# A change to a kernel

A Trainium2 kernel in Tile for eight cores. Each change is traced through the code before it is run; then its result is given, and at the end why.

## The inputs

From the reference program:

~~~python
kernel_name = 'mk_seq_postln_d1_jaxref_r8_45a0e1'
~~~

The reference program's inputs, by name, type and shape, before any split over the cores:

~~~text
L0_attn_x: bfloat16 [2, 1024, 128]
L0_attn_w_qkv: bfloat16 [128, 384]
L0_attn_q_scale: bfloat16 [8]
L0_attn_k_scale: bfloat16 [8]
L0_attn_w_proj: bfloat16 [128, 128]
L0_attn_b_proj: bfloat16 [128]
L0_ffn_w1_w: bfloat16 [512, 128]
L0_ffn_w1_s: bfloat16 [512]
L0_ffn_w2_w: bfloat16 [512, 128]
L0_ffn_w2_s: bfloat16 [512]
L0_ffn_h1_w: bfloat16 [512, 512]
L0_ffn_h1_s: bfloat16 [512]
L0_ffn_h2_w: bfloat16 [512, 512]
L0_ffn_h2_s: bfloat16 [512]
L0_ffn_w3_w: bfloat16 [128, 512]
L0_ffn_w3_s: bfloat16 [128]
~~~

## The kernel

This version passes the check below.

~~~python
from contextlib import ExitStack
import numpy as np
import ml_dtypes
import concourse.bass as bass
from concourse import mybir
BF = mybir.dt.bfloat16
F32 = mybir.dt.float32
ACT = mybir.ActivationFunctionType
ALU = mybir.AluOpType
ET = mybir.EngineType
N = 1024
C = 128
G8 = [list(range(8))]
SAFE = 15.0
LNEXP = "natural_log_exp_and_others"
def input_shard_spec():
    return {"L0_attn_x": ("core_a", ("core_b", "hbm"), None)}
def _consts():
    bf = ml_dtypes.bfloat16
    p = np.arange(128)
    freqs = 1.0 / 1250 ** (np.arange(4, dtype=np.float32) / 4)
    cols = np.arange(N)
    blk, r = cols // 256, cols % 256
    tok = blk * 256 + 2 * (r % 128) + r // 128
    ang = np.outer(freqs[p % 4], tok.astype(np.float32)).astype(np.float32)
    cos = np.cos(ang)
    sin = np.sin(ang) * np.where((p % 8) < 4, -1.0, 1.0)[:, None]
    rope = np.stack([cos.reshape(128, 4, 256), sin.reshape(128, 4, 256)], axis=2)
    onesbd = np.zeros((128, 4, 32))
    for j in range(4):
        onesbd[:, j, 8 * j:8 * j + 8] = 1
    mask = ((p[:, None] % 32) // 8 == np.arange(4)[None, :]).astype(np.float32)
    second = np.concatenate([onesbd.reshape(128, 128), mask], axis=1)
    return rope.astype(bf), second.astype(bf)
def kernel(tc, ins, outs):
    nc = tc.nc
    x = ins["L0_attn_x"]
    out = outs[0]
    rope_np, second_np = _consts()
    rope_d = nc.inline_tensor(rope_np, "rope_tab")
    second_d = nc.inline_tensor(second_np, "second_tab")
    with (
        tc.tile_pool(name="const", bufs=1) as cp,
        tc.tile_pool(name="work", bufs=2) as wp,
        tc.tile_pool(name="psM", bufs=1, space=bass.MemoryType.PSUM) as psM,
        tc.manual_schedule(engines={ET.PE, ET.Activation, ET.DVE, ET.SP}),
    ):
        grp = nc.sync.snap(nc.sync.partition_id() % 4)
        xown = cp.tile([128, 2, C], BF, name="xown")
        nc.scalar.dma_start(out=xown[:], in_=x[0, :, :].rearrange("(p j) f -> p j f", j=2))
        wqkv = cp.tile([128, 384], BF, name="wqkv")
        nc.scalar.dma_start(out=wqkv[:], in_=ins["L0_attn_w_qkv"][:, :])
        qks = cp.tile([8, 2], BF, name="qks")
        nc.scalar.dma_start(out=qks[:, 0:1], in_=ins["L0_attn_q_scale"][:].unsqueeze(1))
        nc.scalar.dma_start(out=qks[:, 1:2], in_=ins["L0_attn_k_scale"][:].unsqueeze(1))
        nc.scalar.preload_act_table_set(LNEXP)
        rope = cp.tile([128, 2, 256], BF, name="rope")
        nc.sync.dma_start(out=rope[:], in_=rope_d[:, bass.ds(grp, 1), :, :].squeeze(1))
        second = cp.tile([128, 132], BF, name="second")
        nc.sync.dma_start(out=second[:], in_=second_d[:, :])
        onesbd = second[:, 0:128].rearrange("p (j m) -> p j m", j=4)
        mask = second[:, 128:132]
        identt = cp.tile([128, 128], BF, name="identt")
        ident = identt[:]
        nc.gpsimd.memset(ident.bitcast(mybir.dt.uint32), 0)
        nc.gpsimd.affine_select(out=ident, in_=ident, compare_op=ALU.not_equal, fill=1.0, base=0,
                                pattern=[[-1, 128]], channel_multiplier=1)
        blk1 = cp.tile([128, 16, 8], BF, name="blk1")
        nc.gpsimd.memset(blk1[:], 1.0)
        nc.gpsimd.affine_select(out=blk1[:], in_=blk1[:], compare_op=ALU.is_ge, fill=0.0, base=0,
                                pattern=[[-8, 16], [0, 8]], channel_multiplier=1)
        nc.gpsimd.affine_select(out=blk1[:], in_=blk1[:], compare_op=ALU.is_ge, fill=0.0, base=7,
                                pattern=[[8, 16], [0, 8]], channel_multiplier=-1)
        blockones = blk1[:].rearrange("p b d -> p (b d)")
        sel = cp.tile([8, 2, 16, 8], BF, name="sel")
        nc.gpsimd.tensor_copy(out=sel[:, 0], in_=ident[0:8, 0:8].unsqueeze(1).broadcast_to([8, 16, 8]))
        for h in range(2):
            src = ident[0:8, 4 - 4 * h:8 - 4 * h].unsqueeze(1).broadcast_to([8, 16, 4])
            nc.gpsimd.tensor_copy(out=sel[:, 1, :, 4 * h:4 * h + 4], in_=src)
        vbd = cp.tile([128, 8, 544], BF, name="vbd")
        nc.gpsimd.memset(vbd[:].bitcast(mybir.dt.uint32), 0)
        qrow = cp.tile([1, 2, 2, 4], BF, name="qrow")
        for i, nm in enumerate(("L0_attn_q_scale", "L0_attn_k_scale")):
            nc.sync.dma_start(out=qrow[:, i].rearrange("o h d -> o (h d)"), in_=ins[nm][None, :])
        qsqr = cp.tile([1, 2, 2, 4], F32, name="qsqr")
        nc.gpsimd.tensor_tensor(out=qsqr[:], in0=qrow[:], in1=qrow[:], op=ALU.mult)
        qpr = cp.tile([1, 2, 2, 4], F32, name="qpr")
        nc.gpsimd.tensor_tensor(out=qpr[:], in0=qsqr[:, 0].unsqueeze(2).broadcast_to([1, 2, 2, 4]),
                                in1=qsqr[:, 1].unsqueeze(1).broadcast_to([1, 2, 2, 4]), op=ALU.mult)
        qm1 = cp.tile([1, 1], F32, name="qm1")
        flag = cp.tile([1, 1], mybir.dt.int32, name="flag")
        zero = cp.tile([128, 512], BF, name="zero")
        nc.vector.memset(zero[:], 0.0)
        epsq = cp.tile([128, 1], F32, name="epsq")
        nc.vector.memset(epsq[:], 1e-6)
        epsl = cp.tile([128, 1], F32, name="epsl")
        nc.vector.memset(epsl[:], 1e-5)
        ones1 = cp.tile([1, 128], BF, name="ones1")
        nc.vector.memset(ones1[:], 1.0)
        vpid = nc.vector.partition_id()
        base = vpid // 4 * 4
        slots = [nc.vector.snap(base + (vpid + i) % 4) for i in range(1, 4)]
        def vslot(kt):
            return (vbd[:, kt, :].rearrange("p (j c) -> p j c", j=4)[:, :, 0:128]
                    .rearrange("p j (g m) -> p j g m", m=32)[:, :, :, 0:8])
        def warm(n, tag="pv", cols=512):
            pw = psM.tile([128, 512], F32, name="pw", tag=tag)
            for i in range(n):
                nc.tensor.matmul(pw[:, 0:cols], lhsT=zero[:, 0:128], rhs=zero[:, 0:cols], start=True, stop=True)
        kmine = cp.tile([128, 256], BF, name="kmine")
        vmine = cp.tile([128, 2, 128], BF, name="vmine")
        kev = cp.tile([128, 8, 256], BF, name="kev")
        vev = cp.tile([128, 8, 256], BF, name="vev")
        kT = cp.tile([128, 3, 256], BF, name="kT")
        qbd = cp.tile([128, 4, 256], BF, name="qbd")
        xT = cp.tile([128, 256], BF, name="xT")
        scal = cp.tile([128, 2, 2], F32, name="scal")
        psI_cm = tc.tile_pool(name="psI", bufs=1, space=bass.MemoryType.PSUM)
        psI = psI_cm.__enter__()
        def bankI(nm, cols=256):
            return psI.tile([128, cols], F32, name=nm)
        pkr, pqr, psw, pv0, pmk, pmq = (bankI("pkr"), bankI("pqr"), bankI("psw", 512), bankI("pv0", 260),
                                        bankI("pmk"), bankI("pmq"))
        warm(4)
        pt = psM.tile([128, 256], BF, name="pt", tag="m")
        for j in range(2):
            nc.tensor.transpose(pt[:, j * 128:(j + 1) * 128], xown[:, j, :], ident)
        nc.vector.tensor_copy(out=xT[:], in_=pt[:])
        wsw = cp.tile([128, 256], BF, name="wsw")
        wv = wqkv[:, 0:256].rearrange("p (h t d) -> p h t d", t=2, d=4)
        wd = wsw[:].rearrange("p (h t d) -> p h t d", t=2, d=4)
        for t in range(2):
            nc.vector.tensor_copy(out=wd[:, :, t, :], in_=wv[:, :, 1 - t, :])
        nc.tensor.matmul(pkr[:], lhsT=wqkv[:, 128:256], rhs=xT[:], start=True, stop=True)
        nc.tensor.matmul(pqr[:], lhsT=wqkv[:, 0:128], rhs=xT[:], start=True, stop=True)
        nc.tensor.matmul(psw[:, 0:256], lhsT=wsw[:, 128:256], rhs=xT[:], start=True, stop=True)
        for s in range(2):
            nc.tensor.matmul(pv0[:, 256 + 2 * s:258 + 2 * s], lhsT=sel[:, s].rearrange("d r e -> d (r e)"),
                             rhs=qks[:], start=True, stop=True)
        nc.tensor.matmul(psw[:, 256:512], lhsT=wsw[:, 0:128], rhs=xT[:], start=True, stop=True)
        nc.vector.tensor_copy(out=scal[:], in_=pv0[:, 256:260].rearrange("p (s a) -> p s a", s=2))
        def sc(i, s):
            return scal[:, s, i:i + 1]
        def wt(nm, dt=BF):
            return wp.tile([128, 256], dt, name=nm)
        sqk, sqq, t1k, t2k, t1q, t2q = (wt(n) for n in ("sqk", "sqq", "t1k", "t2k", "t1q", "t2q"))
        a1q, a2q, uk, uq, rsk, rsq, qn = (wt(n) for n in ("a1q", "a2q", "uk", "uq", "rsk", "rsq", "qn"))
        lnk, lnq = wt("lnk", F32), wt("lnq", F32)
        nc.scalar.activation(out=sqk[:], in_=pkr[:], func=ACT.Square)
        nc.scalar.activation(out=sqq[:], in_=pqr[:], func=ACT.Square)
        nc.tensor.matmul(pmk[:], lhsT=blockones, rhs=sqk[:], start=True, stop=True)
        nc.tensor.matmul(pmq[:], lhsT=blockones, rhs=sqq[:], start=True, stop=True)
        for j in range(2):
            nc.tensor.matmul(pv0[:, j * 128:(j + 1) * 128], lhsT=xT[:, j * 128:(j + 1) * 128],
                             rhs=wqkv[:, 256:384], start=True, stop=True)
        warm(5)
        nc.scalar.activation(out=a1q[:], in_=pqr[:], func=ACT.Copy, scale=sc(0, 0))
        nc.scalar.activation(out=lnk[:], in_=pmk[:], func=ACT.Ln, scale=0.125, bias=epsq[:])
        nc.scalar.activation(out=lnq[:], in_=pmq[:], func=ACT.Ln, scale=0.125, bias=epsq[:])
        nc.scalar.activation(out=rsk[:], in_=lnk[:], func=ACT.Exp, scale=-0.5)
        nc.scalar.activation(out=a2q[:], in_=psw[:, 256:512], func=ACT.Copy, scale=sc(0, 1))
        nc.scalar.activation(out=rsq[:], in_=lnq[:], func=ACT.Exp, scale=-0.5)
        nc.scalar.activation(out=vmine[:].rearrange("p j f -> p (j f)"), in_=pv0[:, 0:256], func=ACT.Copy)
        def tt(o, a, b, op=ALU.mult):
            nc.vector.tensor_tensor(out=o[:], in0=a[:], in1=b[:], op=op)
        nc.vector.scalar_tensor_tensor(out=t1k[:], in0=pkr[:], scalar=sc(1, 0), in1=rope[:, 0, :],
                                       op0=ALU.mult, op1=ALU.mult)
        nc.vector.scalar_tensor_tensor(out=t2k[:], in0=psw[:, 0:256], scalar=sc(1, 1), in1=rope[:, 1, :],
                                       op0=ALU.mult, op1=ALU.mult)
        nc.vector.tensor_tensor(out=t1q[:], in0=a1q[:], in1=rope[:, 0, :], op=ALU.mult)
        tt(uk, t1k, t2k, ALU.add)
        nc.vector.tensor_reduce(out=qm1[:], in_=qpr[:], axis=mybir.AxisListType.XYZ, op=ALU.max)
        nc.vector.tensor_tensor(out=t2q[:], in0=a2q[:], in1=rope[:, 1, :], op=ALU.mult)
        tt(kmine, uk, rsk)
        tt(uq, t1q, t2q, ALU.add)
        nc.vector.tensor_scalar(out=flag[:], in0=qm1[:], scalar1=SAFE * SAFE, scalar2=None, op0=ALU.is_le)
        tt(qn, uq, rsq)
        for j in range(4):
            nc.vector.tensor_scalar(out=qbd[:, j, :], in0=qn[:], scalar1=mask[:, j:j + 1], scalar2=None, op0=ALU.mult)
        for kt in range(2):
            nc.vector.tensor_copy(out=vslot(kt), in_=vmine[:, kt, :].rearrange("p (g j m) -> p j g m", g=4, j=4))
        psI_cm.__exit__(None, None, None)
        with tc.collective(replica_groups=G8, shared_outs=[vev[:], kev[:]], sems=2) as cc:
            cc.remote_dma_broadcast_einops(kev[:], kmine[:], remote_sem=cc.sems[1], repeat="R p f -> S p R f")
            cc.remote_dma_broadcast_einops(vev[:], vmine[:].rearrange("p j f -> p (j f)"), remote_sem=cc.sems[0],
                                           repeat="R p f -> S p R f")
            cc.wait_inc(cc.sems[0], 16, acquire=[vev[:]])
            cc.wait_inc(cc.sems[1], 16, acquire=[kev[:]])
        def load(shape, nm, src, eng=nc.sync):
            t = cp.tile(shape, BF, name=nm)
            eng.dma_start(out=t[:], in_=src)
            return t
        wproj = load([128, C], "wproj", ins["L0_attn_w_proj"][:, :])
        bproj = load([1, C], "bproj", ins["L0_attn_b_proj"][None, :])
        w12 = cp.tile([128, 2, 4, 128], BF, name="w12")
        hh = cp.tile([128, 2, 4, 512], BF, name="hh")
        sraw = cp.tile([128, 4, 4], BF, name="sraw")
        for i, nm in enumerate(("w1", "w2", "h1", "h2")):
            nc.sync.dma_start(out=sraw[:, i, :], in_=ins["L0_ffn_" + nm + "_s"][:].rearrange("(p a) -> p a", a=4))
        s3 = load([128, 1], "s3", ins["L0_ffn_w3_s"][:].unsqueeze(1))
        for i, nm in enumerate(("w1", "w2")):
            nc.sync.dma_start(out=w12[:, i], in_=ins["L0_ffn_" + nm + "_w"][:, :].rearrange("(p a) i -> p a i", a=4))
        for i, nm in enumerate(("h1", "h2")):
            nc.sync.dma_start(out=hh[:, i], in_=ins["L0_ffn_" + nm + "_w"][:, :].rearrange("(p a) i -> p a i", a=4))
        w3 = load([128, 512], "w3", ins["L0_ffn_w3_w"][:, :])
        def attend(slow):
            stack = ExitStack()
            ap_ = stack.enter_context(tc.tile_pool(name="aconst", bufs=1))
            aw = stack.enter_context(tc.tile_pool(name="awork", bufs=2))
            app = stack.enter_context(tc.tile_pool(name="apbuf", bufs=4))
            psS_cm = tc.tile_pool(name="psS", bufs=2, space=bass.MemoryType.PSUM)
            psS = psS_cm.__enter__()
            sf = ap_.tile([128, 4, 4], F32, name="sf")
            s3f = ap_.tile([128, 1], F32, name="s3f")
            w12s = ap_.tile([128, 2, 4, 128], BF, name="w12s")
            hs = ap_.tile([128, 2, 4, 512], BF, name="hs")
            w3s = ap_.tile([128, 512], BF, name="w3s")
            w12T = ap_.tile([128, 2, 4, 128], BF, name="w12T")
            hT = ap_.tile([128, 2, 4, 4, 128], BF, name="hT")
            w3T = ap_.tile([128, 4, 128], BF, name="w3T")
            def wtrans(srcs, dst):
                ptw = psM.tile([128, 1024], BF, name="ptw", tag="m")
                for i, s in enumerate(srcs):
                    nc.tensor.transpose(ptw[:, i * 128:(i + 1) * 128], s, ident)
                nc.vector.tensor_copy(out=dst, in_=ptw[:, 0:128 * len(srcs)])
            def scale_cols(dst, src, s):
                nc.vector.tensor_scalar(out=dst, in0=src, scalar1=s, scalar2=None, op0=ALU.mult)
            def kv_block(i):
                nc.vector.tensor_copy(out=kT[:, i, :], in_=kev[:, bass.ds(slots[i], 1), :].squeeze(1))
                for j in range(2):
                    src = vev[:, bass.ds(slots[i], 1), j * 128:(j + 1) * 128].squeeze(1)
                    nc.vector.tensor_copy(out=vslot(2 * i + 2 + j), in_=src.rearrange("p (g j m) -> p j g m", g=4, j=4))
            def f_scales():
                nc.vector.tensor_copy(out=sf[:], in_=sraw[:])
                nc.vector.tensor_copy(out=s3f[:], in_=s3[:])
                for i in range(2):
                    for a in range(4):
                        scale_cols(w12s[:, i, a, :], w12[:, i, a, :], sf[:, i, a:a + 1])
            def f_w12():
                wtrans([w12s[:, i, a, :] for i in range(2) for a in range(4)],
                       w12T[:].rearrange("p i a m -> p (i a m)"))
            def f_hs(i):
                def f():
                    for a in range(4):
                        scale_cols(hs[:, i, a, :], hh[:, i, a, :], sf[:, 2 + i, a:a + 1])
                return f
            def f_h(i, b):
                def f():
                    wtrans([hs[:, i, a, ib::4] for ib in (2 * b, 2 * b + 1) for a in range(4)],
                           hT[:, i, 2 * b:2 * b + 2].rearrange("p b a m -> p (b a m)"))
                return f
            def f_w3():
                scale_cols(w3s[:], w3[:], s3f[:])
                wtrans([w3s[:, ib::4] for ib in range(4)], w3T[:].rearrange("p a o -> p (a o)"))
            fill = {2: [lambda: kv_block(0), lambda: kv_block(1), lambda: kv_block(2)],
                    6: [f_scales], 7: [f_w12], 8: [f_hs(0)], 9: [f_h(0, 0)], 10: [f_h(0, 1)],
                    11: [f_hs(1)], 12: [f_h(1, 0)], 13: [f_h(1, 1)], 14: [f_w3]}
            pvt = psM.tile([128, 512], F32, name="pvt", tag="pv")
            units = [(kt, hh_, g) for kt in range(8) for hh_ in range(2) for g in range(4)]
            groups = [units[u:u + 3] for u in range(0, 64, 3)]
            NG = len(groups)
            seen = [0] * 4
            def keys(kt, g):
                if kt < 2:
                    return kmine[32 * g:32 * g + 32, kt * 128:(kt + 1) * 128]
                return kT[32 * g:32 * g + 32, (kt - 2) // 2, (kt % 2) * 128:(kt % 2 + 1) * 128]
            if slow:
                sel4 = ap_.tile([128, 4, 128], BF, name="sel4")
                nc.gpsimd.memset(sel4[:], 0.0)
                for g in range(4):
                    nc.gpsimd.affine_select(out=sel4[:], in_=sel4[:], compare_op=ALU.not_equal, fill=1.0,
                                            base=-32 * g, pattern=[[-1, 4], [0, 128]], channel_multiplier=1)
                neg = ap_.tile([128, 2, 128], BF, name="neg")
                nc.vector.memset(neg[:], 0.0)
                negT = ap_.tile([128, 256], BF, name="negT")
                for i in range(3):
                    kv_block(i)
                for h in range(16):
                    g, j = h // 4, h % 4
                    rows = slice(32 * g, 32 * g + 32)
                    for a in range(2):
                        pM = psS.tile([128, 3, 512], F32, name="pM", tag="S")
                        for b in range(4):
                            kb = kmine[rows, :] if b == 0 else kT[rows, b - 1, :]
                            nc.tensor.matmul(pM[:, b // 2, (b % 2) * 256:(b % 2 + 1) * 256],
                                             lhsT=qbd[rows, j, a * 128:(a + 1) * 128], rhs=kb, start=True, stop=True)
                        nc.vector.tensor_reduce(out=neg[:, a, 32 * g + j:32 * g + j + 1],
                                                in_=pM[:, 0:2, :], axis=mybir.AxisListType.XY, op=ALU.max)
                for a in range(2):
                    pN = psM.tile([128, 128], BF, name="pN", tag="m")
                    nc.tensor.transpose(pN[:], neg[:, a, :], ident)
                    nc.vector.tensor_scalar(out=negT[:, a * 128:(a + 1) * 128], in0=pN[:], scalar1=-1.0, scalar2=None,
                                            op0=ALU.mult)
                fill.pop(2)
            def scores(gi):
                pS = psS.tile([128, 3, 512], F32, name="pS", tag="S")
                for i, (kt, h2_, g) in enumerate(groups[gi]):
                    rows = slice(32 * g, 32 * g + 32)
                    if not slow:
                        nc.tensor.matmul(pS[:, i, :], lhsT=keys(kt, g), rhs=qbd[rows, 2 * h2_:2 * h2_ + 2, :],
                                         start=True, stop=True)
                    for j in (2 * h2_, 2 * h2_ + 1) if slow else ():
                        part = pS[:, i, (j % 2) * 256:(j % 2 + 1) * 256]
                        nc.tensor.matmul(part, lhsT=keys(kt, g), rhs=qbd[rows, j, :], start=True, stop=False)
                        nc.tensor.matmul(part, lhsT=sel4[rows, j, :], rhs=negT[rows, :], start=False, stop=True)
                return pS
            def exps(gi, pS):
                n = len(groups[gi])
                P = app.tile([128, 3, 512], BF, name="P")
                nc.scalar.activation(out=P[:, 0:n, :], in_=pS[:, 0:n, :], func=ACT.Exp, scale=float(8 ** -0.5))
                return P
            def values(gi, P):
                for jj in range(2):
                    for which in (1, 0):
                        for i, (kt, h2_, g) in enumerate(groups[gi]):
                            j = 2 * h2_ + jj
                            lhsT = vbd[:, kt, 128 * j + 32 * g:128 * j + 32 * g + 32] if which == 0 else onesbd[:, j, :]
                            nc.tensor.matmul(
                                pvt[32 * g:32 * g + 32, which * 256:(which + 1) * 256], lhsT=lhsT,
                                rhs=P[:, i, jj * 256:(jj + 1) * 256],
                                start=(seen[g] == 0), stop=(seen[g] == 63), skip_group_check=True)
                            seen[g] += 1
            pS = scores(0)
            prev = None
            for gi in range(NG):
                P = exps(gi, pS)
                if gi + 1 < NG:
                    pS = scores(gi + 1)
                if prev is not None:
                    values(gi - 1, prev)
                prev = P
                for f in fill.get(gi, ()):
                    f()
            values(NG - 1, prev)
            psS_cm.__exit__(None, None, None)
            psT_cm = tc.tile_pool(name="psT", bufs=6, space=bass.MemoryType.PSUM)
            psT = psT_cm.__enter__()
            def bank(cols=512):
                return psT.tile([128, cols], F32, name="pT", tag="T")
            def half(a):
                return slice(a * 128, (a + 1) * 128)
            lnd = aw.tile([128, 256], F32, name="lnd")
            rden = aw.tile([128, 256], F32, name="rden")
            aT = aw.tile([128, 256], BF, name="aT")
            py = [bank(128) for _ in range(2)]
            for a in range(2):
                nc.tensor.matmul(py[a][:], lhsT=xT[:, half(a)], rhs=ident, start=True, stop=False)
                nc.tensor.matmul(py[a][:], lhsT=ones1[:], rhs=bproj[:], start=False, stop=False)
            warm(1, "m")
            for a in range(2):
                nc.scalar.activation(out=lnd[:, half(a)], in_=pvt[:, 256 + a * 128:256 + (a + 1) * 128], func=ACT.Ln,
                                     scale=2.0 ** -10)
            for a in range(2):
                nc.scalar.activation(out=rden[:, half(a)], in_=lnd[:, half(a)], func=ACT.Exp, scale=-1.0)
            for a in range(2):
                nc.vector.scalar_tensor_tensor(out=aT[:, half(a)], in0=pvt[:, half(a)], scalar=2.0 ** -10,
                                               in1=rden[:, half(a)], op0=ALU.mult, op1=ALU.mult)
                nc.tensor.matmul(py[a][:], lhsT=aT[:, half(a)], rhs=wproj[:], start=False, stop=True)
            def layernorm(ps, dst, split):
                st = aw.tile([128, 2, 6], F32, name="st")
                mv = aw.tile([128, 2, 2], F32, name="mv")
                for a in range(2):
                    nc.vector.bn_stats(out=st[:, a, :], in_=ps[a][:])
                for a in range(2):
                    nc.vector.bn_aggr(out=mv[:, a, :], in_=st[:, a, :])
                l = aw.tile([128, 2], F32, name="l")
                nc.scalar.activation(out=l[:], in_=mv[:, :, 1], func=ACT.Ln, bias=epsl[:])
                r = aw.tile([128, 2], F32, name="r")
                nc.scalar.activation(out=r[:], in_=l[:], func=ACT.Exp, scale=-0.5)
                if split:
                    nb = aw.tile([128, 1], F32, name="nb")
                    nc.vector.scalar_tensor_tensor(out=nb[:], in0=mv[:, 1, 0:1], scalar=-1.0, in1=r[:, 1:2],
                                                   op0=ALU.mult, op1=ALU.mult)
                    nc.scalar.activation(out=dst[1], in_=ps[1][:], func=ACT.Identity, scale=r[:, 1:2], bias=nb[:])
                for a in range(1 if split else 2):
                    nc.vector.tensor_scalar(out=dst[a], in0=ps[a][:], scalar1=mv[:, a, 0:1], scalar2=r[:, a:a + 1],
                                            op0=ALU.subtract, op1=ALU.mult)
            x1 = [aw.tile([128, 128], BF, name=f"x1{a}") for a in range(2)]
            layernorm(py, [t[:] for t in x1], False)
            nc.scalar.preload_act_table_set("silu_and_others")
            warm(6, "m")
            x1T = aw.tile([128, 256], BF, name="x1T")
            for a in range(2):
                pt1 = psT.tile([128, 128], BF, name="pt1", tag="T")
                nc.tensor.transpose(pt1[:], x1[a][:], ident)
                nc.vector.tensor_copy(out=x1T[:, half(a)], in_=pt1[:])
            h0 = aw.tile([128, 4, 256], BF, name="h0")
            for a in range(4):
                pf = bank()
                for i in range(2):
                    nc.tensor.matmul(pf[:, 256 * i:256 * i + 256], lhsT=w12T[:, i, a, :], rhs=x1T[:],
                                     start=True, stop=True)
                gt = aw.tile([128, 256], BF, name="gt", bufs=4)
                nc.scalar.activation(out=gt[:], in_=pf[:, 0:256], func=ACT.Silu)
                nc.vector.tensor_tensor(out=h0[:, a, :], in0=pf[:, 256:512], in1=gt[:], op=ALU.mult)
            nc.scalar.preload_act_table_set("gelu_and_others")
            order = [(0, 0), (0, 1), (0, 2), (0, 3), (1, 0), (1, 1), (2, 0), (1, 2), (3, 0), (2, 1), (3, 1), (2, 2),
                     (3, 2), (1, 3), (2, 3), (3, 3)]
            def layer(hin, li, tag):
                ho = aw.tile([128, 4, 256], BF, name=tag)
                ph = [bank(256) for _ in range(4)]
                for i, a in order:
                    nc.tensor.matmul(ph[a][:], lhsT=hT[:, li, i, a, :], rhs=hin[:, i, :], start=(i == 0), stop=(i == 3))
                for a in range(4):
                    nc.scalar.activation(out=ho[:, a, :], in_=ph[a][:], func=ACT.Gelu)
                return ho
            h1 = layer(h0, 0, "h1")
            h2 = layer(h1, 1, "h2")
            nc.scalar.preload_act_table_set(LNEXP)
            pz = [bank(128) for _ in range(2)]
            for a in range(2):
                nc.tensor.matmul(pz[a][:], lhsT=x1T[:, half(a)], rhs=ident, start=True, stop=False)
            for i in range(4):
                for a in range(2):
                    nc.tensor.matmul(pz[a][:], lhsT=h2[:, i, half(a)], rhs=w3T[:, i, :], start=False, stop=(i == 3))
            y = ap_.tile([128, 256], BF, name="y")
            layernorm(pz, [y[:, half(a)] for a in range(2)], True)
            psT_cm.__exit__(None, None, None)
            every = ap_.tile([128, 8, 256], BF, name="every")
            with tc.collective(replica_groups=G8, shared_outs=[every[:]], sems=1) as cc:
                (recv,) = cc.sems
                cc.remote_dma_broadcast_einops(every[:], y[:], remote_sem=recv, repeat="R p f -> S p R f")
                cc.wait_inc(recv, 16, acquire=[every[:]])
            nc.sync.dma_start(
                out=out[:, :, :].rearrange("b (r p j) f -> p (b r) (j f)", p=128, j=2),
                in_=every[:])
            stack.close()
        safe = nc.values_load(flag[:])
        with tc.If(safe != 0, preferred_fallthrough_block=True) as cmp:
            attend(False)
        with cmp.Else():
            attend(True)
~~~

## The check

Each version is built for the chip and then run in the instruction-level simulator with its race detector on. The run must end, and the outputs must be finite and agree with the reference within bounds. A version can fail by a data race, a semaphore race, a deadlock, NaN or inf, wrong values, a read of memory that it has not written, or a refusal by the build. The simulator fills memory that was never written with NaN and refuses most reads of bytes that still belong to an earlier tile. Tile gives a tile its slot at its first write; tiles of one tag take their slots in the order in which the code first writes them, while other ready work may be reordered; a deadlock over slots is found when the kernel is built. The race detector takes semaphore waits and drains, with what follows from them, as order. Queue order serves between TensorE's matmuls and transposes, except in the row-tile case below; on another engine it does not order a compute instruction's write after an earlier compute instruction's read, whatever the distance. It also counts as data races, when nothing orders them, two engines on one PSUM bank and 32-partition quadrant, reads included; two matmuls from different row tiles of one tiling mode into one bank and quadrant; and two Pool instructions in which different Q7 cores both read or both write the same 16 partitions, the cores being counted from each operand's start partition. A wait on an engine's compute instruction covers its earlier compute instructions. Most reads of SBUF or PSUM bytes last written under another tensor's name are refused, padding included.

## Change 1, to the kernel above

~~~diff
--- before.py
+++ after.py
@@ -3,6 +3,8 @@
 import ml_dtypes
 import concourse.bass as bass
 from concourse import mybir
+from concourse.kernels.custom_comms.operand import get_peer_info
+from concourse.libnrt import ArmIdentity
 BF = mybir.dt.bfloat16
 F32 = mybir.dt.float32
 ACT = mybir.ActivationFunctionType
@@ -32,6 +34,13 @@
     mask = ((p[:, None] % 32) // 8 == np.arange(4)[None, :]).astype(np.float32)
     second = np.concatenate([onesbd.reshape(128, 128), mask], axis=1)
     return rope.astype(bf), second.astype(bf)
+def _route_to_rank0(arm, n, places):
+    if not places:
+        for k in range(n):
+            a = ArmIdentity(k, n=n)
+            places[a.node_id_4, a.logical] = a.pa
+    rank0 = places[arm.node_id_4, arm.logical - arm.logical % 8]
+    return get_peer_info(arm.pa, rank0)
 def kernel(tc, ins, outs):
     nc = tc.nc
     x = ins["L0_attn_x"]
@@ -153,7 +162,11 @@
         for j in range(2):
             nc.tensor.matmul(pv0[:, j * 128:(j + 1) * 128], lhsT=xT[:, j * 128:(j + 1) * 128],
                              rhs=wqkv[:, 256:384], start=True, stop=True)
-        warm(5)
+        warm(6)
+        nc.vector.scalar_tensor_tensor(out=t1k[:], in0=pkr[:], scalar=sc(1, 0), in1=rope[:, 0, :],
+                                       op0=ALU.mult, op1=ALU.mult)
+        nc.vector.scalar_tensor_tensor(out=t2k[:], in0=psw[:, 0:256], scalar=sc(1, 1), in1=rope[:, 1, :],
+                                       op0=ALU.mult, op1=ALU.mult)
         nc.scalar.activation(out=a1q[:], in_=pqr[:], func=ACT.Copy, scale=sc(0, 0))
         nc.scalar.activation(out=lnk[:], in_=pmk[:], func=ACT.Ln, scale=0.125, bias=epsq[:])
         nc.scalar.activation(out=lnq[:], in_=pmq[:], func=ACT.Ln, scale=0.125, bias=epsq[:])
@@ -163,10 +176,6 @@
         nc.scalar.activation(out=vmine[:].rearrange("p j f -> p (j f)"), in_=pv0[:, 0:256], func=ACT.Copy)
         def tt(o, a, b, op=ALU.mult):
             nc.vector.tensor_tensor(out=o[:], in0=a[:], in1=b[:], op=op)
-        nc.vector.scalar_tensor_tensor(out=t1k[:], in0=pkr[:], scalar=sc(1, 0), in1=rope[:, 0, :],
-                                       op0=ALU.mult, op1=ALU.mult)
-        nc.vector.scalar_tensor_tensor(out=t2k[:], in0=psw[:, 0:256], scalar=sc(1, 1), in1=rope[:, 1, :],
-                                       op0=ALU.mult, op1=ALU.mult)
         nc.vector.tensor_tensor(out=t1q[:], in0=a1q[:], in1=rope[:, 0, :], op=ALU.mult)
         tt(uk, t1k, t2k, ALU.add)
         nc.vector.tensor_reduce(out=qm1[:], in_=qpr[:], axis=mybir.AxisListType.XYZ, op=ALU.max)
@@ -186,6 +195,8 @@
                                            repeat="R p f -> S p R f")
             cc.wait_inc(cc.sems[0], 16, acquire=[vev[:]])
             cc.wait_inc(cc.sems[1], 16, acquire=[kev[:]])
+        every = cp.tile([128, 8, 256], BF, name="every")
+        nc.gpsimd.memset(every[:].bitcast(mybir.dt.uint32), 0)
         def load(shape, nm, src, eng=nc.sync):
             t = cp.tile(shape, BF, name=nm)
             eng.dma_start(out=t[:], in_=src)
@@ -416,11 +427,20 @@
             y = ap_.tile([128, 256], BF, name="y")
             layernorm(pz, [y[:, half(a)] for a in range(2)], True)
             psT_cm.__exit__(None, None, None)
-            every = ap_.tile([128, 8, 256], BF, name="every")
             with tc.collective(replica_groups=G8, shared_outs=[every[:]], sems=1) as cc:
                 (recv,) = cc.sems
-                cc.remote_dma_broadcast_einops(every[:], y[:], remote_sem=recv, repeat="R p f -> S p R f")
-                cc.wait_inc(recv, 16, acquire=[every[:]])
+                places = {}
+                for arm in tc.SwitchCoreId([ET.Pool], n=128):
+                    to = _route_to_rank0(arm, 128, places)
+                    r = arm.logical % 8
+                    cc.remote_dma(every[:, r, :], y[:], remote_sem=recv, pid=to.peer_pid,
+                                  routing_id=to.peer_routing_id, dma_engine_mask=to.peer_dma_mask)
+                    if r == 0:
+                        total = 0
+                        for i in range(8):
+                            src = places[arm.node_id_4, arm.logical + i]
+                            total += get_peer_info(src, arm.pa).peer_dma_mask.bit_count()
+                        cc.wait_inc(recv, total, acquire=[every[:]])
             nc.sync.dma_start(
                 out=out[:, :, :].rearrange("b (r p j) f -> p (b r) (j f)", p=128, j=2),
                 in_=every[:])
~~~

### Trace

1. Hunks in order.
 - Imports: `get_peer_info`, `ArmIdentity`; build-time only.
 - `_route_to_rank0`: fills the dict `places`, returns the route from an arm's core to the group's rank 0.
 - `warm(5)` becomes `warm(6)`: one more matmul into tag "pv" of psM. `t1k` and `t2k` are traced before the ScalarE group; they touch banks pkr and psw, plus scal and rope.
 - The old places of `t1k` and `t2k` are removed.
 - `every` moves from `ap_` to `cp`, with a Pool memset as uint32.
 - The broadcast of `y` becomes one `cc.remote_dma` per core to rank 0, inside `tc.SwitchCoreId([ET.Pool], n=128)`. Only arms with r == 0 wait on `recv`, for `total`.

2. `warm(6)`: zero is [128,512] and was memset by VectorE. Each matmul writes 512 fp32 = 2048 bytes, one bank, with start=True and stop=True. The six overwrite the same bank on TensorE, and the tile is never read. The next user of tag "pv" is `pvt`, whose first matmul comes later on the same queue. The sixth matmul brings no new access kind.

3. Moved VectorE pair. Are the operands written by then? `t1k` reads pkr (matmul done earlier in the code), `sc(1, 0)` = scal[:,0,1:2] (copied from pv0 before), and rope (a sync DMA). `t2k` reads psw[:,0:256]. All have writers above, under the same names. The tiles t1k and t2k are created in the `wt` line above. `tt` is defined later, but neither moved line calls it.

4. Each has one PSUM tensor input, the other tensor being rope in SBUF, so the rule of at most one PSUM tensor input for VectorE holds. scal is an SBUF F32 [128,1] pointer. All operands start at partition 0.

5. Does the move put two engines on one bank? psw is read by VectorE in `t2k` and by ScalarE in `a2q`. The Trainium skill's PSUM page counts even reads against reads on one bank and quadrant as a collision. Both are reads of one tile, and bank tracking serialises a same-bank pair of two engines in traced order: formerly a2q then t2k, now t2k then a2q. pkr is read by `sqk` on ScalarE, then by t1k; that order is unchanged.

6. Can the new order make a cycle under the manual schedule? VectorE: scal, t1k, t2k, t1q, and so on. ScalarE: sqk, sqq, a1q, lnk, lnq, rsk, a2q. t1k waits for sqk and rope; t2k waits for its matmul; a2q waits for t2k; t1q waits for a1q. No edge leads from a1q or later back to t1k or t2k. No cycle.

7. Space: `every` is 8*256*2 = 4096 bytes per partition. It leaves `aconst`, which is open inside each branch, and enters `const`, which is open throughout. At the peak inside attend the sum is unchanged.

8. Memset: bf16 [128,8,256] as uint32 is [128,8,128], 4-byte words in SBUF, legal for Pool. It writes all 4096 bytes, so a core that receives nothing reads zeros, not NaN, in the final DMA. `every` inside attend resolves to the outer tile, since attend no longer assigns it.

9. Can a peer's write into rank 0's `every` meet rank 0's own memset? `tc.collective(replica_groups=G8, shared_outs=[every[:]], sems=1)` declares every as the shared destination, and a collective has ready signals for which peers wait. A local write of `every` traced before the collective is a dependency of that entry. How the handshake is built is not printed, but vev, kev and the old every rested on the same declaration.

10. Routes. Arm 0: places is filled for k = 0..127; if its core is logical 0, r = 0, rank0 = its own place, destination every[:,0,:]. Arm with logical 5: r = 5, rank0 = logical 0 of that node, destination every[:,5,:]. The arm whose core is the last logical one of its group has r = 7 and slot 7. Destination slices are [128,256], equal to y. The eight slices are disjoint, 512 bytes each, and cover every.

11. Semaphore count. The sender to rank 0 uses `get_peer_info(arm.pa, rank0).peer_dma_mask`. The receiver sums `get_peer_info(src, arm.pa).peer_dma_mask.bit_count()` over logical +0..+7. Direction and pairs match, self included. Does this disagree with the old constant 16? There the count was per eight-source broadcast; here it is derived from the masks actually passed. That one engine's end gives one increment fits the Trainium skill's account of DMA semaphores. On ranks 1..7 nothing increments recv and nothing waits. The wait is for the sum of all senders, so no proper subset can meet it.

12. Removed wait: ranks 1..7 lose `cc.wait_inc(recv, 16, acquire=[every[:]])`. Does their output DMA then race with an incoming write? No core targets their `every`; its only writer there is the Pool memset, tracked by name. On rank 0 the wait stands in the arm, before `nc.sync.dma_start` reads every.

13. y as a source on ranks 1..7: nothing writes y after the send and the pool closes after it, so a late read meets no new writer in printed code. The old self-receipt did not cover the sends to the other cores either.

14. Values. Rank 0's every holds slot b*4+r from core b*4+r, and the rearrange "p (b r) (j f)" places it as before. Ranks 1..7 write zeros to their own `out`. Is that wrong? It is if every core's copy is compared. The lines that say which core's output is compared are not printed. The code is consistent with rank 0's copy being the result, the zero fill making the others finite.

15. Both branches of the If carry the switch; safe is computed from the scale inputs alone, the same on every core, so all cores take the same branch and the handshakes pair up.

16. Weighing. No race, cycle, uninitialised read or illegal operand follows from the printed lines. The riskiest new access is the remote write into rank 0's every over its memset, closed by `shared_outs=[every[:]]`, with the matched sum in `cc.wait_inc(recv, total, ...)`. The remaining doubt is the zero output on ranks 1..7, which would give wrong values if compared. The forecast is a pass.

Verdict before the run: it passes the check (chance of passing: 66 in 100).

### Result

The version passed the check.

## Why change 1 passed

A near version read memory that it had not written, or went out of bounds:

~~~text
concourse.bass_interp.WorkerFailure: Worker process crashed during simulation: 2 (exit code 1), 4 (exit code 1)
Worker 2 raised RuntimeError: Attempt to read data for sbuf tensor every_923 (id: 108) accessed memory that's uninitialized
(The other workers' errors are in this exception's `raised`, and on stderr.)
~~~

From that version to this one:

~~~diff
--- before.py
+++ after.py
@@ -196,4 +196,6 @@
             cc.wait_inc(cc.sems[0], 16, acquire=[vev[:]])
             cc.wait_inc(cc.sems[1], 16, acquire=[kev[:]])
+        every = cp.tile([128, 8, 256], BF, name="every")
+        nc.gpsimd.memset(every[:].bitcast(mybir.dt.uint32), 0)
         def load(shape, nm, src, eng=nc.sync):
             t = cp.tile(shape, BF, name=nm)
@@ -426,5 +428,4 @@
             layernorm(pz, [y[:, half(a)] for a in range(2)], True)
             psT_cm.__exit__(None, None, None)
-            every = ap_.tile([128, 8, 256], BF, name="every")
             with tc.collective(replica_groups=G8, shared_outs=[every[:]], sems=1) as cc:
                 (recv,) = cc.sems
~~~

The change stops filling `every` on seven of each eight cores. Each arm sends `y` only to rank 0, into `every[:, r, :]`, yet every core still runs the final `nc.sync.dma_start` with `in_=every[:]`. The eight slots of 512 bytes cover rank 0's 4096 bytes per partition; on ranks 1 to 7 no slot arrives.

What keeps this right is `nc.gpsimd.memset(every[:].bitcast(mybir.dt.uint32), 0)`. It writes all 4096 bytes under the name the DMA reads. The near version had `every = ap_.tile(...)` before the collective and no memset. Worker 2 stopped with `every_923 ... accessed memory that's uninitialized`, and worker 4 crashed too; its text is not shown, so the same cause there is likely. The deciding rule is the message's and the check's: a DMA's read of unwritten SBUF memory is refused.

On rank 0 the final DMA reads `every` after the join of the arms. There it waits for the largest announced count, the join padding the arms that announced less. `cc.wait_inc` itself only declares the count. `total` sums the bits of the masks for the same sender and receiver pairs that `dma_engine_mask=to.peer_dma_mask` uses, so it matches what lands if each engine in a mask adds one; that increment is not printed, but the pass bears it out. The memset is traced before the collective that shares `every`, and the run reported no race between them.

On a chip. No chip run of this version is shown, and a pass in the simulator leaves that open.

The trace in hindsight. Step 8 decided it: the memset leaves "zeros, not NaN" on cores that receive nothing. Step 11 is false in "nothing increments recv and nothing waits" on ranks 1 to 7: the join pads those arms to the largest count, and the final DMA after the join waits for it. Step 12 is false in "the wait stands in the arm": `cc.wait_inc` executes nothing there; the DMA's own wait, after the join, carries the order. Step 1 is false for the same reasons in "Only arms with r == 0 wait": no arm waits on `recv` for `total`, and on every core the DMA after the join does. Step 10's "Arm 0: ... r = 0" rests on arm 0's core being logical 0; the map from `k` to `a.logical` is not printed. Step 9 rested on the unprinted handshake and step 14 on the unprinted comparison. The pass settles that zeros on ranks 1 to 7 are accepted by the check, and that no race was found on `every`.

To carry over. When a broadcast to all cores becomes a send to one rank, check every later read of the receive buffer on the other ranks, and find the line that writes those bytes there under the same name.
